# Cross-attention key/value phase: max-score matmuls interleaved into the projection groups, and scratch DMAs for V and the rotary tables merged

A Trainium2 kernel in raw Bass, reviewed for correctness before it was run.

## The reference

~~~python
import numpy as np
import jax
import jax.numpy as jnp
def _softmax(x, axis=-1):
    return jax.nn.softmax(x, axis=axis)
def _gelu(x):
    return jax.nn.gelu(x, approximate=True)
def _silu(x):
    return jax.nn.silu(x)
def _sigmoid(x):
    return jax.nn.sigmoid(x)
def _layernorm(x, axis=-1, eps=1e-05):
    m = jnp.mean(x, axis=axis, keepdims=True)
    v = jnp.var(x, axis=axis, keepdims=True)
    return (x - m) / jnp.sqrt(v + eps)
def _scatter_add(tgt, idx, src, axis=0):
    return tgt.at[idx].add(src)
def _segment_sum(src, seg, n):
    return jax.ops.segment_sum(src, seg, n)
kernel_name = 'mk_perceiver_d1_seqx_r2_62171c'
def setup_inputs(seed: int=0):
    np.random.seed(seed)
    _w = jnp.asarray
    def _rec_inputs():
        import jax
        import jax.numpy as jnp
        _rk = jax.random.key(seed)
        x = -0.0002928 + 1 * jax.random.normal(jax.random.fold_in(_rk, 1), (1, 512, 512), jnp.float32)
        _lenS = 512 - jax.random.randint(jax.random.fold_in(_rk, 7), (1,), 0, max(1, 512 // 4) + 1, jnp.int32)
        _lenS2 = 8192 - jax.random.randint(jax.random.fold_in(_rk, 8), (1,), 0, max(1, 8192 // 4) + 1, jnp.int32)
        _ctx_1024P = jax.random.normal(jax.random.fold_in(_rk, 11), (1, 16, 512), jnp.float32)
        _ctx_1024c = jax.random.dirichlet(jax.random.fold_in(_rk, 511), 0.3 * jnp.ones((16,), jnp.float32), (1, 8192))
        _ctx_1024t = jnp.einsum('bsk,bkd->bsd', _ctx_1024c, _ctx_1024P)
        _ctx_1024t = _ctx_1024t * jax.lax.rsqrt(jnp.mean(jnp.square(_ctx_1024t)) + 1e-12) * 0.953939
        ctx_1024 = 4.13588e-05 + 0.999923 * (_ctx_1024t + 0.3 * jax.random.normal(jax.random.fold_in(_rk, 611), (1, 8192, 512), jnp.float32))
        itok_BxS_0_4095 = jax.random.randint(jax.random.fold_in(_rk, 12), (1, 512), 0, 2048, jnp.int32)
        itok_BxS2_1_4095 = jax.random.randint(jax.random.fold_in(_rk, 13), (1, 8192), 1, 2048, jnp.int32)
        return (x, ctx_1024, itok_BxS_0_4095, itok_BxS2_1_4095)
    x, ctx_1024, itok_BxS_0_4095, itok_BxS2_1_4095 = _rec_inputs()
    def _L0_xattn_setup():
        import jax, jax.numpy as jnp
        import numpy as np
        N_EMBED = 512
        N_HEAD = 16
        HEAD_DIM = N_EMBED // N_HEAD
        ROPE_BASE = 10000.0
        def rotate_half(x):
            x1, x2 = jnp.split(x, 2, axis=-1)
            return jnp.concatenate((-x2, x1), axis=-1)
        def rope_cos_sin(position_ids):
            inv_freq = 1.0 / ROPE_BASE ** (jnp.arange(0, HEAD_DIM, 2, dtype=jnp.float32) / HEAD_DIM)
            freqs = position_ids.astype(jnp.float32)[:, :, None] * inv_freq[None, None, :]
            emb = jnp.concatenate((freqs, freqs), axis=-1)
            return (jnp.cos(emb), jnp.sin(emb))
        def apply_rope(x, cos, sin):
            cos = cos[:, None, :, :]
            sin = sin[:, None, :, :]
            return x * cos + rotate_half(x) * sin
        key = jax.random.key(seed)
        ks = jax.random.split(key, 10)
        B, Tx, Ty = (4, 512, 1024)
        x = jax.random.normal(ks[0], (B, Tx, N_EMBED), dtype=jnp.float32)
        y = jax.random.normal(ks[1], (B, Ty, N_EMBED), dtype=jnp.float32)
        x_pos = jnp.sort(jax.random.randint(ks[2], (B, Tx), 0, 2048), axis=-1)
        y_pos = jnp.sort(jax.random.randint(ks[3], (B, Ty), 0, 2048), axis=-1)
        s = 1.0 / np.sqrt(N_EMBED)
        W_q = jax.random.normal(ks[4], (N_EMBED, N_EMBED), dtype=jnp.float32) * s
        b_q = jnp.zeros((N_EMBED,), dtype=jnp.float32)
        W_kv = jax.random.normal(ks[5], (N_EMBED, 2 * N_EMBED), dtype=jnp.float32) * s
        b_kv = jnp.zeros((2 * N_EMBED,), dtype=jnp.float32)
        W_o = jax.random.normal(ks[6], (N_EMBED, N_EMBED), dtype=jnp.float32) * s
        b_o = jnp.zeros((N_EMBED,), dtype=jnp.float32)
        return {'x': x, 'y': y, 'W_q': W_q, 'b_q': b_q, 'W_kv': W_kv, 'b_kv': b_kv, 'W_o': W_o, 'b_o': b_o, 'x_pos': x_pos, 'y_pos': y_pos}
    _L0_xattn_all = _L0_xattn_setup()
    _L0_xattn_in = {k: v for k, v in _L0_xattn_all.items() if k in ('W_q', 'b_q', 'W_kv', 'b_kv', 'W_o', 'b_o')}
    del _L0_xattn_all
    def _L0_attn_setup():
        import jax, jax.numpy as jnp
        import numpy as np
        import math
        RIEMANN_ZEROS_IM = (14.134725142, 21.022039639, 25.01085758, 30.424876126, 32.935061588, 37.586178159, 40.918719012, 43.327073281, 48.005150881, 49.773832478, 52.970321478, 56.446247697, 59.347044003, 60.831778525, 65.112544048, 67.079810529, 69.546401711, 72.067157674, 75.704690699, 77.144840069, 79.33737502, 82.910380854, 84.735492981, 87.425274613, 88.809111208, 92.491899271, 94.651344041, 95.870634228, 98.831194218, 101.317851006, 103.72553804, 105.446623052)
        D_MODEL = 512
        N_HEADS = 16
        D_HEAD = D_MODEL // N_HEADS
        N_PAIRS = D_HEAD // 2
        _gamma = np.asarray(RIEMANN_ZEROS_IM[:N_PAIRS], dtype=np.float32)
        INV_FREQ = jnp.asarray(1.0 / (_gamma / _gamma[0]))
        def _rotate(x, cos, sin):
            x1 = x[..., 0::2]
            x2 = x[..., 1::2]
            rx1 = x1 * cos - x2 * sin
            rx2 = x1 * sin + x2 * cos
            return jnp.stack([rx1, rx2], axis=-1).reshape(x.shape)
        key = jax.random.key(seed)
        k1, k2, k3 = jax.random.split(key, 3)
        b, n = (4, 1024)
        x = jax.random.normal(k1, (b, n, D_MODEL), dtype=jnp.float32)
        w_qkv = jax.random.normal(k2, (D_MODEL, 3 * D_MODEL), dtype=jnp.float32) / math.sqrt(D_MODEL)
        w_o = jax.random.normal(k3, (D_MODEL, D_MODEL), dtype=jnp.float32) / math.sqrt(D_MODEL)
        log_scale = jnp.zeros((N_HEADS,), dtype=jnp.float32)
        return {'x': x, 'w_qkv': w_qkv, 'w_o': w_o, 'log_scale': log_scale}
    _L0_attn_all = _L0_attn_setup()
    _L0_attn_in = {k: v for k, v in _L0_attn_all.items() if k in ('w_qkv', 'w_o', 'log_scale')}
    del _L0_attn_all
    def _L0_ffn_setup():
        import jax, jax.numpy as jnp
        import numpy as np
        TOPK = 4
        key = jax.random.key(seed)
        ks = jax.random.split(key, 9)
        B, T, D = (4, 1024, 512)
        E, H = (32, 128)
        HS = H * TOPK
        s = lambda k, shape, fan: jax.random.normal(k, shape, dtype=jnp.float32) / np.sqrt(fan)
        return {'x': jax.random.normal(ks[0], (B, T, D), dtype=jnp.float32), 'router_w': s(ks[1], (E, D), D), 'router_bias': jnp.zeros((E,), dtype=jnp.float32), 'gate_w': s(ks[2], (E, H, D), D), 'up_w': s(ks[3], (E, H, D), D), 'down_w': s(ks[4], (E, D, H), H), 'sgate_w': s(ks[5], (HS, D), D), 'sup_w': s(ks[6], (HS, D), D), 'sdown_w': s(ks[7], (D, HS), HS)}
    _L0_ffn_all = _L0_ffn_setup()
    _L0_ffn_in = {k: v for k, v in _L0_ffn_all.items() if k in ('router_w', 'router_bias', 'gate_w', 'up_w', 'down_w', 'sgate_w', 'sup_w', 'sdown_w')}
    del _L0_ffn_all
    return {'x': x, 'ctx_1024': ctx_1024, 'itok_BxS_0_4095': itok_BxS_0_4095, 'itok_BxS2_1_4095': itok_BxS2_1_4095, 'L0_xattn_W_q': _L0_xattn_in['W_q'], 'L0_xattn_b_q': _L0_xattn_in['b_q'], 'L0_xattn_W_kv': _L0_xattn_in['W_kv'], 'L0_xattn_b_kv': _L0_xattn_in['b_kv'], 'L0_xattn_W_o': _L0_xattn_in['W_o'], 'L0_xattn_b_o': _L0_xattn_in['b_o'], 'L0_attn_w_qkv': _L0_attn_in['w_qkv'], 'L0_attn_w_o': _L0_attn_in['w_o'], 'L0_attn_log_scale': _L0_attn_in['log_scale'], 'L0_ffn_router_w': _L0_ffn_in['router_w'], 'L0_ffn_router_bias': _L0_ffn_in['router_bias'], 'L0_ffn_gate_w': _L0_ffn_in['gate_w'], 'L0_ffn_up_w': _L0_ffn_in['up_w'], 'L0_ffn_down_w': _L0_ffn_in['down_w'], 'L0_ffn_sgate_w': _L0_ffn_in['sgate_w'], 'L0_ffn_sup_w': _L0_ffn_in['sup_w'], 'L0_ffn_sdown_w': _L0_ffn_in['sdown_w']}
def reference(x, ctx_1024, itok_BxS_0_4095, itok_BxS2_1_4095, L0_xattn_W_q, L0_xattn_b_q, L0_xattn_W_kv, L0_xattn_b_kv, L0_xattn_W_o, L0_xattn_b_o, L0_attn_w_qkv, L0_attn_w_o, L0_attn_log_scale, L0_ffn_router_w, L0_ffn_router_bias, L0_ffn_gate_w, L0_ffn_up_w, L0_ffn_down_w, L0_ffn_sgate_w, L0_ffn_sup_w, L0_ffn_sdown_w):
    import jax
    import jax.numpy as jnp
    def _L0_xattn_ref(x, y, W_q, b_q, W_kv, b_kv, W_o, b_o, x_pos, y_pos):
        import jax, jax.numpy as jnp
        import numpy as np
        N_EMBED = 512
        N_HEAD = 16
        HEAD_DIM = N_EMBED // N_HEAD
        ROPE_BASE = 10000.0
        def rotate_half(x):
            x1, x2 = jnp.split(x, 2, axis=-1)
            return jnp.concatenate((-x2, x1), axis=-1)
        def rope_cos_sin(position_ids):
            inv_freq = 1.0 / ROPE_BASE ** (jnp.arange(0, HEAD_DIM, 2, dtype=jnp.float32) / HEAD_DIM)
            freqs = position_ids.astype(jnp.float32)[:, :, None] * inv_freq[None, None, :]
            emb = jnp.concatenate((freqs, freqs), axis=-1)
            return (jnp.cos(emb), jnp.sin(emb))
        def apply_rope(x, cos, sin):
            cos = cos[:, None, :, :]
            sin = sin[:, None, :, :]
            return x * cos + rotate_half(x) * sin
        B, Tx, C = x.shape
        Ty = y.shape[1]
        q = x @ W_q + b_q
        kv = y @ W_kv + b_kv
        k, v = jnp.split(kv, 2, axis=-1)
        q = q.reshape(B, Tx, N_HEAD, HEAD_DIM).transpose(0, 2, 1, 3)
        k = k.reshape(B, Ty, N_HEAD, HEAD_DIM).transpose(0, 2, 1, 3)
        v = v.reshape(B, Ty, N_HEAD, HEAD_DIM).transpose(0, 2, 1, 3)
        cos_q, sin_q = rope_cos_sin(x_pos)
        cos_k, sin_k = rope_cos_sin(y_pos)
        q = apply_rope(q, cos_q, sin_q)
        k = apply_rope(k, cos_k, sin_k)
        scale = 1.0 / np.sqrt(HEAD_DIM)
        scores = jnp.einsum('bhqd,bhkd->bhqk', q, k) * scale
        attn = jax.nn.softmax(scores, axis=-1)
        out = jnp.einsum('bhqk,bhkd->bhqd', attn, v)
        out = out.transpose(0, 2, 1, 3).reshape(B, Tx, C)
        return out @ W_o + b_o
    def _L0_attn_ref(x, w_qkv, w_o, log_scale):
        import jax, jax.numpy as jnp
        import numpy as np
        import math
        RIEMANN_ZEROS_IM = (14.134725142, 21.022039639, 25.01085758, 30.424876126, 32.935061588, 37.586178159, 40.918719012, 43.327073281, 48.005150881, 49.773832478, 52.970321478, 56.446247697, 59.347044003, 60.831778525, 65.112544048, 67.079810529, 69.546401711, 72.067157674, 75.704690699, 77.144840069, 79.33737502, 82.910380854, 84.735492981, 87.425274613, 88.809111208, 92.491899271, 94.651344041, 95.870634228, 98.831194218, 101.317851006, 103.72553804, 105.446623052)
        D_MODEL = 512
        N_HEADS = 16
        D_HEAD = D_MODEL // N_HEADS
        N_PAIRS = D_HEAD // 2
        _gamma = np.asarray(RIEMANN_ZEROS_IM[:N_PAIRS], dtype=np.float32)
        INV_FREQ = jnp.asarray(1.0 / (_gamma / _gamma[0]))
        def _rotate(x, cos, sin):
            x1 = x[..., 0::2]
            x2 = x[..., 1::2]
            rx1 = x1 * cos - x2 * sin
            rx2 = x1 * sin + x2 * cos
            return jnp.stack([rx1, rx2], axis=-1).reshape(x.shape)
        b, n, d = x.shape
        qkv = (x @ w_qkv).reshape(b, n, 3, N_HEADS, D_HEAD)
        q, k, v = (qkv[:, :, 0], qkv[:, :, 1], qkv[:, :, 2])
        q = q.transpose(0, 2, 1, 3)
        k = k.transpose(0, 2, 1, 3)
        v = v.transpose(0, 2, 1, 3)
        scale = jnp.exp(log_scale)
        pos = jnp.arange(n, dtype=jnp.float32)
        theta = pos[None, None, :, None] * INV_FREQ[None, None, None, :] * scale[None, :, None, None]
        cos, sin = (jnp.cos(theta), jnp.sin(theta))
        q = _rotate(q, cos, sin)
        k = _rotate(k, cos, sin)
        scores = jnp.einsum('bhqd,bhkd->bhqk', q, k) / math.sqrt(D_HEAD)
        causal = jnp.tril(jnp.ones((n, n), dtype=bool))
        scores = jnp.where(causal[None, None], scores, -jnp.inf)
        attn = jax.nn.softmax(scores, axis=-1)
        out = jnp.einsum('bhqk,bhkd->bhqd', attn, v)
        out = out.transpose(0, 2, 1, 3).reshape(b, n, d)
        return out @ w_o
    def _L0_ffn_ref(x, router_w, router_bias, gate_w, up_w, down_w, sgate_w, sup_w, sdown_w):
        import jax, jax.numpy as jnp
        import numpy as np
        TOPK = 4
        B, T, D = x.shape
        flat = x.reshape(B * T, D)
        logits = flat.astype(jnp.float32) @ router_w.T + router_bias
        scores = jax.nn.softmax(logits, axis=-1)
        topk_scores, topk_idx = jax.lax.top_k(scores, TOPK)
        topk_scores = topk_scores / jnp.clip(topk_scores.sum(axis=-1, keepdims=True), 1e-12, None)
        h = jax.nn.silu(jnp.einsum('nd,ehd->neh', flat, gate_w)) * jnp.einsum('nd,ehd->neh', flat, up_w)
        expert_out = jnp.einsum('neh,edh->ned', h, down_w)
        sel = jnp.take_along_axis(expert_out, topk_idx[:, :, None], axis=1)
        out = (sel * topk_scores.astype(flat.dtype)[:, :, None]).sum(axis=1)
        out = out + jax.nn.silu(flat @ sgate_w.T) * (flat @ sup_w.T) @ sdown_w.T
        return out.reshape(B, T, D)
    x = x + _L0_xattn_ref(_layernorm(x, axis=-1), ctx_1024, L0_xattn_W_q, L0_xattn_b_q, L0_xattn_W_kv, L0_xattn_b_kv, L0_xattn_W_o, L0_xattn_b_o, itok_BxS_0_4095, itok_BxS2_1_4095)
    x = x + _L0_attn_ref(_layernorm(x, axis=-1), L0_attn_w_qkv, L0_attn_w_o, L0_attn_log_scale)
    x = x + _L0_ffn_ref(_layernorm(x, axis=-1), L0_ffn_router_w, L0_ffn_router_bias, L0_ffn_gate_w, L0_ffn_up_w, L0_ffn_down_w, L0_ffn_sgate_w, L0_ffn_sup_w, L0_ffn_sdown_w)
    return x
_drawn_inputs = setup_inputs
def setup_inputs(seed=0):
    import zlib
    import numpy as np
    out = dict(_drawn_inputs(seed))
    spreads = {'L0_xattn_b_q': (0.0, 0.419),
     'L0_xattn_b_kv': (0.0, 0.1),
     'L0_xattn_b_o': (0.0, 0.1),
     'L0_attn_log_scale': (0.0, 0.1),
     'L0_ffn_router_bias': (0.0, 0.1)}
    factors = {}
    for name, (base, spread) in spreads.items():
        noise = np.random.default_rng([zlib.crc32(name.encode()), seed]).standard_normal(out[name].shape)
        drawn = base * np.exp(spread * noise) if base else spread * noise
        out[name] = jnp.asarray(drawn.astype(out[name].dtype))
    for name, factor in factors.items():
        out[name] = (out[name] * factor).astype(out[name].dtype)
    return out
~~~

## The kernel before

This version passed the check below.

Parts that the change does not touch are left out, as marked.

~~~python
import math
from contextlib import ExitStack
import concourse.bass as bass
from concourse import mybir
F32 = mybir.dt.float32
F32R = mybir.dt.float32r
I32 = mybir.dt.int32
ALU = mybir.AluOpType
ACT = mybir.ActivationFunctionType
AX = mybir.AxisListType.X
T = 512
D = 512
NKEY = 8192
NCH = 16
NE = 36
SCALE = 1.0 / math.sqrt(32.0)
EPS = 1e-5
MAGIC = 12582912.0
INV2PI = 0.15915494309189535
P2A = 6.28125
P2B = 0.0019350051879882812
P2C = 3.019915981956753e-07
HALF_PI = 1.5707963267948966
NEG = -1.0e30
class Engine:
    def __init__(self, e, sem):
        self.e, self.sem, self.n, self.seen = e, sem, 0, {}
    def wait(self, *marks):
        for m in marks:
            if m is None:
# ... lines 31 to 35 left out
            if self.seen.get(id(sem), 0) < value:
                self.e.wait_ge(sem, value)
                self.seen[id(sem)] = value
    def sig(self, ins):
        self.n += 1
        ins.then_inc(self.sem, 1)
        return (self.sem, self.n)
    def last(self):
        return (self.sem, self.n) if self.n else None
class Lane:
    def __init__(self, sem):
        self.sem, self.n = sem, 0
    def dma(self, q, out, in_):
        out, in_ = (a.bitcast(F32) if a.dtype == F32R else a for a in (out, in_))
        q.e.dma_start(out, in_).then_inc(self.sem, 16)
        self.n += 16
        return (self.sem, self.n)
def build(nc, A, out):
    top = ExitStack()
    with top:
        def sem(name):
            return top.enter_context(nc.semaphore(name))
        PE = Engine(nc.tensor, sem("pe_done"))
        DV = Engine(nc.vector, sem("dve_done"))
        AC = Engine(nc.scalar, sem("act_done"))
        PL = Engine(nc.gpsimd, sem("pool_done"))
        SP = Engine(nc.sync, sem("sp_done"))
        lanes = []
        def lane(name):
            lanes.append(Lane(sem(name)))
            return lanes[-1]
        def stack():
            st = ExitStack()
            def sb(name, shape, dt=F32):
                return st.enter_context(nc.sbuf_tensor(name, shape, dt))
            return st, sb
        def barrier():
            marks = [x.last() for x in (PE, DV, AC, PL)] + [(l.sem, l.n) for l in lanes if l.n]
            for x in (PE, DV, AC, PL, SP):
                x.wait(marks)
        def split(src, hi, lo, ready, free=None, lo_engine=None):
            AC.wait(ready, free)
            m = AC.sig(nc.scalar.copy(hi, src))
            x = lo_engine or DV
            x.wait(ready, free, m)
            return x.sig(x.e.tensor_tensor(lo, src, hi.bitcast(F32), ALU.subtract))
        def mm3(o, lh, ll, rh, rl, nk, first=True, last=True):
            for k in range(nk):
                nc.tensor.matmul(o, lh(k), rh(k), start=first and k == 0, stop=False)
                nc.tensor.matmul(o, lh(k), rl(k), start=False, stop=False)
                ins = nc.tensor.matmul(o, ll(k), rh(k), start=False, stop=last and k == nk - 1)
            return ins
        kscr = nc.dram_tensor("kscr", (4, NCH, 2, 128, 512), F32, kind="Internal").ap()
        vscr = nc.dram_tensor("vscr", (4, NCH, 128, 4, 128), F32, kind="Internal").ap()
        cscr = nc.dram_tensor("cscr", (8, 2, 2, 16, 2, 512), F32, kind="Internal").ap()
        wscr = nc.dram_tensor("wscr", (NE, 512), F32, kind="Internal").ap()
        PS = top.enter_context(nc.psum_tensor("PS", [128, 8, 512], F32))
        base, sbp = stack()
        ident = sbp("ident", [128, 128])
        cst = sbp("cst", [128, 48])
        ones = sbp("ones", [128, 32])
        X = sbp("X", [128, 4, 512])
        st6 = sbp("st6", [128, 4, 6])
        mv = sbp("mv", [128, 4, 2])
        rstd = sbp("rstd", [128, 4])
        epst = sbp("epst", [128, 1])
        l_c = lane("l_const")
        l_a = lane("l_a")
        l_b = lane("l_b")
        l_w = lane("l_w")
        t_const = l_c.dma(SP, ident[:, :], A["c_ident"])
        t_const = l_c.dma(SP, cst[:, :], A["cst"])
        t_x = l_a.dma(SP, X[:, :, :], A["x"].rearrange("o (t p) d -> p (o t) d", p=128))
        t_ones = DV.sig(nc.vector.memset(ones[:, :], 1.0))
        t_eps = DV.sig(nc.vector.memset(epst[:, :], EPS))
        def layernorm_T(src, xn, hT, lT, ready, free=None):
            DV.wait(ready)
            for t in range(4):
                m = DV.sig(nc.vector.bn_stats(st6[:, t, :], src[:, t, :]))
            DV.wait(m)
            for t in range(4):
                m = DV.sig(nc.vector.bn_aggr(mv[:, t, :], st6[:, t, :]))
            AC.wait(m, t_eps)
            m = AC.sig(nc.scalar.activation(rstd[:, :], mv[:, :, 1], ACT.Sqrt, bias=epst[:, 0:1]))
            DV.wait(m)
            m = DV.sig(nc.vector.reciprocal(rstd[:, :], rstd[:, :]))
            DV.wait(m, free)
            norm = []
            for t in range(4):
                norm.append(DV.sig(nc.vector.tensor_scalar(xn[:, t, :], src[:, t, :], mv[:, t, 0:1], rstd[:, t:t + 1],
                                                           ALU.subtract, ALU.mult)))
            return transpose_split(lambda t, c: xn[:, t, c * 128:(c + 1) * 128], hT, lT, norm, free)
        def transpose_split(blk, hT, lT, ready, free=None):
            PE.wait(ready, t_const, free)
            tr = []
# ... lines 131 to 140 left out
        ql = sbc("ql", [128, 4, 512], F32R)
        mpart = sbc("mpart", [128, 16, 4, NCH])
        s1, sb1 = stack()
        Wh = sb1("Wh", [128, 4, 1024], F32R)
        Wl = sb1("Wl", [128, 4, 1024], F32R)
        Qbd = sb1("Qbd", [128, 16, 512], F32R)
        t_qbd0 = PL.sig(nc.gpsimd.memset(Qbd[:, :, :].bitcast(F32), 0.0))
        p0, sb0 = stack()
        wq = sb0("wq", [128, 4, 512])
# ... lines 150 to 155 left out
        red = sb0("red", [128, 1536])
        cs3 = sb0("cs3", [128, 3, 1536])
        xn = sb0("xn", [128, 4, 512])
        xh = sb0("xh", [128, 4, 512], F32R)
# ... lines 160 to 162 left out
        for b in range(8):
            tp = l_b.dma(AC, posi[16 * b:16 * b + 16, 0:1024],
                         A["pos_k"][0:1, b * 1024:(b + 1) * 1024].to_broadcast([16, 1024]))
        tp = l_b.dma(AC, posi[:, 1024:1536], A["pos_q"].to_broadcast([128, 512]))
        t_wq = l_w.dma(SP, wkv[:, :, :], A["wkv"].rearrange("(k p) n -> p k n", p=128))
        def sincos(a, n_, r, cosv, sinv, ready):
            done = []
            for shift, dst in ((0.0, sinv), (0.25, cosv)):
                DV.wait(ready, done)
                m = DV.sig(nc.vector.tensor_scalar(n_, a, INV2PI, shift, ALU.mult, ALU.add))
                DV.wait(m)
                m = DV.sig(nc.vector.tensor_scalar(n_, n_, MAGIC, MAGIC, ALU.add, ALU.subtract))
                DV.wait(m)
                m = DV.sig(nc.vector.scalar_tensor_tensor(r, n_, -P2A, a, ALU.mult, ALU.add))
                for part in (P2B, P2C):
                    DV.wait(m)
                    m = DV.sig(nc.vector.scalar_tensor_tensor(r, n_, -part, r, ALU.mult, ALU.add))
                if shift:
                    DV.wait(m)
                    m = DV.sig(nc.vector.tensor_scalar(r, r, HALF_PI, None, ALU.add))
                DV.wait(m)
                m = DV.sig(nc.vector.tensor_scalar(r, r, 3.1415925, -3.1415925, ALU.min, ALU.max))
                AC.wait(m)
                done.append(AC.sig(nc.scalar.activation(dst, r, ACT.Sin)))
            return done
        t_q = layernorm_T(X, xn, xh, xl, t_x)
        DV.wait(tp, t_const)
        m = DV.sig(nc.vector.tensor_copy(ang[:, :], posi[:, :]))
        DV.wait(m)
        m = DV.sig(nc.vector.tensor_scalar(ang[:, :], ang[:, :], cst[:, 0:1], None, ALU.mult))
        t_cs = sincos(ang[:, :], nn[:, :], red[:, :], cs3[:, 0, :], cs3[:, 1, :], m)
        DV.wait(t_cs)
        t_neg = DV.sig(nc.vector.tensor_scalar(cs3[:, 2, 0:1024], cs3[:, 1, 0:1024], -1.0, None, ALU.mult))
        t_sgn = DV.sig(nc.vector.tensor_scalar(cs3[:, 2, 1024:1536], cs3[:, 1, 1024:1536], cst[:, 1:2], None, ALU.mult))
        SP.wait(t_cs, t_neg)
        for s in range(2):
            for hf in range(2):
                for t, src in ((0, 0), (1, 2 - s)):
                    for b in range(8):
                        t_cscr = l_c.dma(SP, cscr[b, hf, s, :, t, :], cs3[16 * b:16 * b + 16, src, hf * 512:(hf + 1) * 512])
        t_wqs = split(wq[:, :, :], wqh[:, :, :], wql[:, :, :], t_wq)
        t_wkv = split(wkv[:, :, :], Wh[:, :, :], Wl[:, :, :], t_wq)
        PE.wait(t_q, t_wqs)
        ev = []
        for g in range(4):
            ins = mm3(PS[:, 4 + g, :], lambda k: wqh[:, k, g * 128:(g + 1) * 128], lambda k: wql[:, k, g * 128:(g + 1) * 128],
                      lambda k: xh[:, k, :], lambda k: xl[:, k, :], 4)
            m = PE.sig(ins)
            AC.wait(m)
            if g == 0:
                AC.wait(t_wqs)
            ev.append(AC.sig(nc.scalar.activation(wq[:, g, :], PS[:, 4 + g, :], ACT.Identity, bias=cst[:, 8 + g:9 + g])))
        def swap(q, ln, dst, src):
            for hd in range(4):
                ln.dma(q, dst[32 * hd:32 * hd + 16, :, :], src[32 * hd + 16:32 * hd + 32, :, :])
                m_ = ln.dma(q, dst[32 * hd + 16:32 * hd + 32, :, :], src[32 * hd:32 * hd + 16, :, :])
            return m_
        SP.wait(ev, t_q)
        t_sw = swap(SP, l_b, xn, wq)
        cosq, sinq = cs3[:, 0, 1024:1536], cs3[:, 2, 1024:1536]
        DV.wait(ev, t_cs, t_sgn, t_sw)
        for g in range(4):
            a = DV.sig(nc.vector.tensor_tensor(wq[:, g, :], wq[:, g, :], cosq, ALU.mult))
            b = DV.sig(nc.vector.tensor_tensor(xn[:, g, :], xn[:, g, :], sinq, ALU.mult))
            DV.wait(a, b)
            m = DV.sig(nc.vector.tensor_tensor(wq[:, g, :], wq[:, g, :], xn[:, g, :], ALU.add))
        t_qs = split(wq[:, :, :], qh[:, :, :], ql[:, :, :], m)
        DV.wait(t_qs, t_qbd0)
        for hd in range(4):
            r = slice(32 * hd, 32 * hd + 32)
            t_qbd = DV.sig(nc.vector.tensor_copy(Qbd[r, hd::4, :], qh[r, :, :].bitcast(F32)))
        barrier()
        p0.close()
        s1b, sbx = stack()
        y = [sbx(f"y{i}", [128, 4, 512]) for i in range(1)]
        yh = [sbx(f"yh{i}", [128, 4, 512], F32R) for i in range(2)]
        yl = [sbx(f"yl{i}", [128, 4, 512], F32R) for i in range(2)]
        kr = sbx("kr", [128, 4, 512])
        ks = sbx("ks", [128, 4, 512])
        kh = [sbx(f"kh{i}", [128, 4, 512], F32R) for i in range(2)]
        kl = sbx("kl", [128, 4, 512], F32R)
        vo = [sbx(f"vo{i}", [128, 4, 512]) for i in range(1)]
        cs = [sbx(f"cs{i}", [128, 2, 512]) for i in range(2)]
        l_y = lane("l_y")
        l_cs = lane("l_cs")
        l_sw = lane("l_sw")
        l_ko = lane("l_ko")
        l_vo = lane("l_vo")
        yin, yhm, ylm, csm = {}, {}, {}, {}
        k_use, kh_out, kl_out, v_out, rope_done, khm = {}, {}, {}, {}, {}, {}
        maxfree = [None] * 3
        pairs = [0]
        bank = [0, [None, None]]
        def load_y(c):
            if c >= NCH:
                return
            SP.wait(yhm.get(c - 1), ylm.get(c - 1), rope_done.get(c - 2))
            yin[c] = l_y.dma(SP, y[0][:, :, :], A["y"][c].rearrange("p (k n) -> p k n", k=4))
            for r in range(4):
                csm[c] = l_cs.dma(SP, cs[c % 2][32 * r:32 * r + 32, :, :],
                                  cscr[c // 2, c % 2].rearrange("s f t n -> (s f) t n"))
        def split_y(c):
            if c >= NCH:
                return
            AC.wait(yin[c], k_use.get(c - 2))
            yhm[c] = AC.sig(nc.scalar.copy(yh[c % 2][:, :, :], y[0][:, :, :]))
            PL.wait(yin[c], k_use.get(c - 2), yhm[c])
            ylm[c] = PL.sig(nc.gpsimd.tensor_tensor(yl[c % 2][:, :, :], y[0][:, :, :], yh[c % 2][:, :, :].bitcast(F32),
                                                    ALU.subtract))
        def max_pair(c, i):
            h, qp = i // 2, i % 2
            g = h // 4
            b = pairs[0] % 3
            pairs[0] += 1
            PE.wait(khm[c], maxfree[b])
            for t in range(2):
                qt = 2 * qp + t
                ins = nc.tensor.matmul(PS[:, 2 * b + t, :], Qbd[:, h, qt * 128:(qt + 1) * 128], kh[c % 2][:, g, :],
                                       start=True, stop=True)
            m = PE.sig(ins)
            DV.wait(m)
            maxfree[b] = DV.sig(nc.vector.tensor_reduce(mpart[:, h, 2 * qp:2 * qp + 2, c], PS[:, 2 * b:2 * b + 2, :],
                                                        AX, ALU.max))
            return m
        max_last = {}
        load_y(0)
        split_y(0)
        load_y(1)
        for c in range(NCH + 1):
            todo = [(c - 1, i) for i in range(32)] if c >= 1 else []
            kev = []
            if c < NCH:
                split_y(c + 1)
                for u in range(8):
                    b = bank[0] % 2
                    bank[0] += 1
                    PE.wait(yhm[c], ylm[c], bank[1][b])
                    H, L = yh[c % 2], yl[c % 2]
                    if u < 4:
                        ins = mm3(PS[:, 6 + b, :], lambda k: Wh[:, k, u * 128:(u + 1) * 128],
                                  lambda k: Wl[:, k, u * 128:(u + 1) * 128], lambda k: H[:, k, :], lambda k: L[:, k, :], 4)
                    else:
                        j = u - 4
                        ins = mm3(PS[:, 6 + b, :], lambda k: H[:, k, j * 128:(j + 1) * 128],
                                  lambda k: L[:, k, j * 128:(j + 1) * 128], lambda k: Wh[:, k, 512:1024],
                                  lambda k: Wl[:, k, 512:1024], 4)
                    m = PE.sig(ins)
                    k_use[c] = m
                    AC.wait(m)
                    if u < 4:
                        AC.wait(rope_done.get(c - 1))
                        m = AC.sig(nc.scalar.activation(kr[:, u, :], PS[:, 6 + b, :], ACT.Identity,
                                                        bias=cst[:, 12 + u:13 + u]))
                        kev.append(m)
                    else:
                        AC.wait(v_out.get(c - 1))
                        m = AC.sig(nc.scalar.copy(vo[0][:, u - 4, :], PS[:, 6 + b, :]))
                        vlast = m
                    bank[1][b] = m
                    if u == 3:
                        SP.wait(kev)
                        t_sw = swap(SP, l_sw, ks, kr)
                        PL.wait(kev, csm[c])
                        cosb = cs[c % 2][:, 0, :]
                        sinb = cs[c % 2][:, 1, :]
                        for g in range(4):
                            a = PL.sig(nc.gpsimd.tensor_tensor(kr[:, g, :], kr[:, g, :], cosb, ALU.mult)) if 0 else None
                        PL.wait(t_sw)
                        for g in range(4):
                            a = PL.sig(nc.gpsimd.tensor_tensor(kr[:, g, :], kr[:, g, :], cosb, ALU.mult))
                            b_ = PL.sig(nc.gpsimd.tensor_tensor(ks[:, g, :], ks[:, g, :], sinb, ALU.mult))
                        PL.wait(a, b_)
                        t_rope = PL.sig(nc.gpsimd.tensor_tensor(kr[:, :, :], kr[:, :, :], ks[:, :, :], ALU.add))
                    for _ in range(4):
                        if todo:
                            max_last[c - 1] = max_pair(*todo.pop(0))
                SP.wait(vlast)
                for g in range(4):
                    v_out[c] = l_vo.dma(SP, vscr[g, c], vo[0][:, :, g * 128:(g + 1) * 128])
                AC.wait(t_rope, max_last.get(c - 2), kh_out.get(c - 2))
                khm[c] = AC.sig(nc.scalar.copy(kh[c % 2][:, :, :], kr[:, :, :]))
                PL.wait(khm[c], kl_out.get(c - 1))
                rope_done[c] = PL.sig(nc.gpsimd.tensor_tensor(kl[:, :, :], kr[:, :, :], kh[c % 2][:, :, :].bitcast(F32),
                                                              ALU.subtract))
                load_y(c + 2)
                SP.wait(khm[c])
                kh_out[c] = l_ko.dma(SP, kscr[:, c, 0].rearrange("g p n -> p g n"), kh[c % 2][:, :, :])
                SP.wait(rope_done[c])
                kl_out[c] = l_ko.dma(SP, kscr[:, c, 1].rearrange("g p n -> p g n"), kl[:, :, :])
                kh_out[c] = kl_out[c]
            else:
                for x in todo:
                    max_pair(*x)
        barrier()
        s1b.close()
        s1.close()
        s2, sb2 = stack()
        OTh = sbc("OTh", [128, 4, 512], F32R)
        OTl = sbc("OTl", [128, 4, 512], F32R)
        Qs = sb2("Qs", [128, 16, 512], F32R)
        nm = sb2("nm", [128, 16, 4])
        nmT = sb2("nmT", [16, 512], F32R)
        kp = [sb2(f"kp{i}", [128, 4, 512], F32R) for i in range(3)]
        vt = [sb2(f"vt{i}", [128, 4, 128]) for i in range(3)]
        P = [sb2(f"P{i}", [128, 4, 512]) for i in range(4)]
        acc = [sb2(f"acc{i}", [128, 4, 512]) for i in range(2)]
        rec = sb2("rec", [128, 512])
        on = sb2("on", [128, 512])
        l_q = lane("l_q")
        l_k = [lane(f"l_k{i}") for i in range(3)]
        l_v = [lane(f"l_v{i}") for i in range(3)]
        def stack_rows(q, ln, dst, parts):
            for i, src in enumerate(parts):
                for hd in range(4):
                    m_ = ln.dma(q, dst[32 * i:32 * i + 32, hd::4, :], src[32 * hd:32 * hd + 32, :, :])
            return m_
        t_qst = stack_rows(SP, l_q, Qs, (qh, ql, qh))
        m = DV.sig(nc.vector.tensor_reduce(nm[:, :, :], mpart[:, :, :, :], AX, ALU.max, negate=True))
        PE.wait(m)
        for qt in range(4):
            ins = nc.tensor.transpose(PS[0:16, 0, qt * 128:(qt + 1) * 128], nm[:, :, qt], ident[:, :])
        m = PE.sig(ins)
        AC.wait(m)
        t_nmT = AC.sig(nc.scalar.copy(nmT[:, :], PS[0:16, 0, :]))
        SP.wait(t_nmT)
        t_qst = l_q.dma(SP, Qs[96:97, :, :], nmT[:, :])
        for i in range(3):
            t_k1 = PL.sig(nc.gpsimd.memset(kp[i][96:97, :, :].bitcast(F32), 1.0))
        NB = 4 * NCH
        kin, vin, qk_use, pv_use = {}, {}, {}, {}
        def load_k(n):
            if n >= NB:
                return
            g, c = n // NCH, n % NCH
            i = n % 3
            SP.wait(pv_use.get(n - 3), qk_use.get(n - 3))
            for r, hl in ((0, 0), (1, 0), (2, 1)):
                kin[n] = l_k[i].dma(SP, kp[i][32 * r:32 * r + 32, :, :], kscr[g, c, hl].rearrange("(h d) n -> d h n", h=4))
            vin[n] = l_v[i].dma(SP, vt[i][:, :, :], vscr[g, c])
        for n in range(2):
            load_k(n)
        spfree = [t_nmT, None, None]
        npair = 0
        Pfree = {}
        expm = {}
        accm = {}
        O, DEN = PS[:, 6, :], PS[:, 7, :]
        ofree = None
        LAG = 2
        total = NB * 4
        PE.wait(t_qst, t_k1, t_ones)
        accw = [None, None]
        def on_pe(kt):
            return kt % 8 == 7
        for s in range(total + LAG):
            if s < total:
                n, j = s // 4, s % 4
                g, kt = s // 64, s % 64
                if j == 2:
                    load_k(n + 2)
                PE.wait(kin[n])
                for pr in range(2):
                    b = npair % 3
                    npair += 1
                    PE.wait(spfree[b])
                    for i in range(2):
                        hd = 2 * pr + i
                        ins = nc.tensor.matmul(PS[:, 2 * b + i, :], kp[n % 3][0:97, hd, j * 128:(j + 1) * 128],
                                               Qs[0:97, 4 * g + hd, :], start=True, stop=True)
                    m = PE.sig(ins)
                    if j == 3:
# ... lines 434 to 437 left out
                if not on_pe(kt):
                    a = acc[g % 2]
                    DV.wait(expm[s, 0], expm[s, 1])
                    if kt == 0:
                        DV.wait(accw[g % 2])
                        accm[s] = DV.sig(nc.vector.tensor_copy(a[:, :, :], P[s % 4][:, :, :]))
                    else:
                        DV.wait(DV.last())
                        accm[s] = DV.sig(nc.vector.tensor_tensor(a[:, :, :], a[:, :, :], P[s % 4][:, :, :], ALU.add))
                    acclast = accm[s]
            if s >= LAG:
                z = s - LAG
                n, j = z // 4, z % 4
                g, kt = z // 64, z % 64
                PE.wait(vin[n], expm[z, 0], expm[z, 1])
                if kt == 0:
                    PE.wait(ofree)
                for hd in range(4):
                    ins = nc.tensor.matmul(PS[32 * hd:32 * hd + 32, 6, :], vt[n % 3][:, j, 32 * hd:32 * hd + 32],
                                           P[z % 4][:, hd, :], start=kt == 0, stop=kt == 63)
                if on_pe(kt):
# ... lines 459 to 462 left out
                if kt == 63:
                    PE.wait(accm[64 * g + 62])
                    for hd in range(4):
                        ins = nc.tensor.matmul(PS[32 * hd:32 * hd + 32, 7, :], ones[:, :], acc[g % 2][:, hd, :],
                                               start=False, stop=True)
                    accw[g % 2] = m = PE.sig(ins)
                    DV.wait(m)
                    m = DV.sig(nc.vector.reciprocal(rec[:, :], DEN))
                    DV.wait(m)
                    ofree = m = DV.sig(nc.vector.tensor_tensor(on[:, :], O, rec[:, :], ALU.mult))
                    DV.wait(m)
                    m = DV.sig(nc.vector.tensor_scalar(on[:, :], on[:, :], cst[:, 16 + g:17 + g], None, ALU.add))
# ... lines 475 to 480 left out
        p3, sb3 = stack()
        def project(wname, OH, OL, extra, tagn):
            st, sbq = stack()
            w = sbq(f"w{tagn}", [128, 4, 512])
# ... lines 485 to 488 left out
            if extra is not None:
                bo = sbq(f"bo{tagn}", [128, 512])
                tb = l_c.dma(SP, bo[:, :], A[extra].to_broadcast([128, 512]))
            PE.wait(split(w[:, :, :], wh[:, :, :], wl[:, :, :], t))
            for qt in range(4):
                ins = mm3(PS[:, qt, :], lambda k: OH[:, k, qt * 128:(qt + 1) * 128], lambda k: OL[:, k, qt * 128:(qt + 1) * 128],
                          lambda k: wh[:, k, :], lambda k: wl[:, k, :], 4)
                m_ = PE.sig(ins)
                DV.wait(m_)
# ... lines 498 to 513 left out
        m = AC.sig(nc.scalar.activation(ex[:, :], cst[:, 4:8], ACT.Exp))
        t_i = l_a.dma(SP, n2[:, 0, :], A["c_pos"].to_broadcast([128, 512]))
        DV.wait(t_i)
        a = DV.sig(nc.vector.tensor_scalar(r2[:, 0, :], n2[:, 0, :], cst[:, 2:3], None, ALU.mult))
        DV.wait(a, m)
        for g in range(4):
            m = DV.sig(nc.vector.tensor_scalar(ang2[:, g, :], r2[:, 0, :], ex[:, g:g + 1], None, ALU.mult))
        t2 = sincos(ang2[:, :, :], n2[:, :, :], r2[:, :, :], cs2[:, 0, :, :], cs2[:, 1, :, :], m)
        DV.wait(t2)
        t_cs2 = DV.sig(nc.vector.tensor_scalar(cs2[:, 1, :, :], cs2[:, 1, :, :], cst[:, 1:2], None, ALU.mult))
        barrier()
        sx.close()
        sy, sbz = stack()
        QK = [sbz(f"QK{i}", [128, 16, 512], F32R) for i in range(2)]
# ... lines 528 to 538 left out
        qkl = sbw("qkl", [128, 4, 512], F32R)
        t_mask = l_c.dma(SP, mask[:, :], A["c_mask"])
        t_xT = layernorm_T(X, xn2, xh2, xl2, t_x)
        use = None
        qks = None
        for part in range(3):
# ... lines 545 to 549 left out
            for u in range(4):
                PE.wait(use)
                o = PS[:, 4 + u, :]
                if part < 2:
                    ins = mm3(o, lambda k: w3h[:, k, u * 128:(u + 1) * 128], lambda k: w3l[:, k, u * 128:(u + 1) * 128],
                              lambda k: xh2[:, k, :], lambda k: xl2[:, k, :], 4)
                else:
                    ins = mm3(o, lambda k: xh2[:, k, u * 128:(u + 1) * 128], lambda k: xl2[:, k, u * 128:(u + 1) * 128],
                              lambda k: w3h[:, k, :], lambda k: w3l[:, k, :], 4)
                m = PE.sig(ins)
                AC.wait(m, qks)
                evs.append(AC.sig(nc.scalar.copy((qk if part < 2 else V2)[:, u, :], o)))
            use = [m] + evs
            if part < 2:
                SP.wait(evs, qks)
                t = swap(SP, l_b, xn2, qk)
                DV.wait(t, evs, t_cs2)
                a = DV.sig(nc.vector.tensor_tensor(qk[:, :, :], qk[:, :, :], cs2[:, 0, :, :], ALU.mult))
                b = DV.sig(nc.vector.tensor_tensor(xn2[:, :, :], xn2[:, :, :], cs2[:, 1, :, :], ALU.mult))
                DV.wait(a, b)
                m = DV.sig(nc.vector.tensor_tensor(qk[:, :, :], qk[:, :, :], xn2[:, :, :], ALU.add))
                m = split(qk[:, :, :], qkh[:, :, :], qkl[:, :, :], m, qks)
                SP.wait(m)
                t_st = stack_rows(SP, l_q, QK[part], (qkh, qkl, qkh) if part == 0 else (qkh, qkh, qkl))
                qks = [m, t_st]
        barrier()
# ... lines 576 to 578 left out
        PT = [sb4(f"PT{i}", [128, 4, 128]) for i in range(3)]
# ... lines 580 to 587 left out
        for s in range(len(units) + 2):
            if s < len(units):
                qt, h = units[s]
                w = 128 * (qt + 1)
                S_ = PS[:, s % 3, 0:w]
                PE.wait(mk.get(("e", s - 3)))
                m = PE.sig(nc.tensor.matmul(S_, QK[0][0:96, h, qt * 128:(qt + 1) * 128], QK[1][0:96, h, 0:w],
                                            start=True, stop=True))
                DV.wait(m, t_mask)
                dg = PS[:, s % 3, w - 128:w]
# ... lines 598 to 600 left out
                DV.wait(m)
                m = DV.sig(nc.vector.tensor_scalar(nb[:, s:s + 1], mx[:, s:s + 1], -SCALE, None, ALU.mult))
                AC.wait(m, mk.get(("t", s - 3)))
                mk["e", s] = AC.sig(nc.scalar.activation(Pm[s % 3][:, 0:w], S_, ACT.Exp, bias=nb[:, s:s + 1], scale=SCALE,
                                                         accum_out=sm[:, qt, h:h + 1]))
            if 1 <= s < len(units) + 1:
# ... lines 607 to 612 left out
                mk["t", z] = PE.sig(ins)
                x, cp = (AC, nc.scalar.copy) if z % 2 else (DV, nc.vector.tensor_copy)
                x.wait(mk["t", z], mk.get(("v", z - 3)))
                mk["c", z] = x.sig(cp(PT[z % 3][:, 0:qt + 1, :],
                                      PS[:, 3 + z % 3, 0:128 * (qt + 1)].rearrange("p (j n) -> p j n", n=128)))
            if s >= 2:
# ... lines 619 to 621 left out
                PE.wait(mk["c", z])
                if h == 0 and qt >= 2:
                    PE.wait(t_at[qt - 2])
                for j in range(qt + 1):
                    ins = nc.tensor.matmul(o, PT[z % 3][:, j, :], V2[:, j, h * 32:(h + 1) * 32], start=j == 0, stop=j == qt)
                mk["v", z] = m = PE.sig(ins)
                if h == 15:
# ... lines 629 to 631 left out
                    t_at.append(DV.sig(nc.vector.tensor_tensor(
                        at[:, qt, :].rearrange("p (h d) -> p h d", d=32),
                        PS[:, 6 + qt % 2, :].rearrange("p (h d) -> p h d", d=32),
                        ri[:, qt, :].rearrange("p (h o) -> p h o", o=1).to_broadcast([128, 16, 32]), ALU.mult)))
        barrier()
        OT2h = sb4("OT2h", [128, 4, 512], F32R)
        OT2l = sb4("OT2l", [128, 4, 512], F32R)
        t = transpose_split(lambda t_, c: at[:, t_, c * 128:(c + 1) * 128], OT2h, OT2l, t_at)
        PE.wait(t)
        st, t_x = project("w_o", OT2h, OT2l, None, "s")
# ... lines 642 to 661 left out
        t_rw = l_w.dma(SP, rw[:, :, :], A["router_w"].rearrange("(k p) n -> p k n", p=128))
        t_rw = l_w.dma(SP, rb[:, :], A["router_b"].to_broadcast([128, 32]))
        t_xT = layernorm_T(X, xn3, xh3, xl3, t_x)
        t_wT0 = PL.sig(nc.gpsimd.memset(wT[:, :], 1.0))
        PE.wait(split(rw[:, :, :], rwh[:, :, :], rwl[:, :, :], t_rw), t_xT)
        for t in range(4):
            ins = mm3(PS[:, 4, t * 32:(t + 1) * 32], lambda k: xh3[:, k, t * 128:(t + 1) * 128],
                      lambda k: xl3[:, k, t * 128:(t + 1) * 128], lambda k: rwh[:, k, :], lambda k: rwl[:, k, :], 4)
        m = PE.sig(ins)
        DV.wait(m)
        for t in range(4):
            m = DV.sig(nc.vector.tensor_tensor(lg[:, t, :], PS[:, 4, t * 32:(t + 1) * 32], rb[:, :], ALU.add))
        DV.wait(m)
        m = DV.sig(nc.vector.tensor_reduce(col[:, :, 0], lg[:, :, :], AX, ALU.max, negate=True))
        AC.wait(m)
        for t in range(4):
# ... lines 678 to 682 left out
        for t in range(4):
            m = DV.sig(nc.vector.tensor_scalar(sc[:, t, :], sc[:, t, :], col[:, t, 2:3], None, ALU.mult))
        DV.wait(m)
        for t in range(4):
# ... lines 687 to 699 left out
        DV.wait(m)
        m = DV.sig(nc.vector.tensor_tensor(rp[:, :, :], rp[:, :, :], sc[:, :, :], ALU.mult))
        DV.wait(m)
        for t in range(4):
            m = DV.sig(nc.vector.tensor_scalar(rp[:, t, :], rp[:, t, :], col[:, t, 1:2], None, ALU.mult))
        PE.wait(m)
        for t in range(4):
# ... lines 707 to 710 left out
        SP.wait(m)
        t_ws = l_c.dma(SP, wscr, wT[:, :])
        barrier()
        W = [sbm(f"We{i}", [128, 1536]) for i in range(3)]
# ... lines 715 to 717 left out
        sg = [sbm(f"sg{i}", [128, 512]) for i in range(2)]
        hf_ = [sbm(f"hf{i}", [128, 512]) for i in range(2)]
        hh = [sbm(f"hh{i}", [128, 512], F32R) for i in range(2)]
        hl_ = [sbm(f"hl{i}", [128, 512], F32R) for i in range(2)]
        l_e = [lane(f"l_e{i}") for i in range(3)]
        win, es, gu, dn, hm, sgm, um = {}, {}, {}, {}, {}, {}, {}
        def load_e(e):
            if e >= NE:
                return
            SP.wait(es.get(e - 3), hm.get(e - 3))
            l_e[e % 3].dma(SP, W[e % 3][:, :], A["w_e"][e])
            win[e] = l_e[e % 3].dma(SP, wb[e % 3][:, :], wscr[e:e + 1, :].to_broadcast([128, 512]))
        def split_e(e):
            if e < NE:
                es[e] = split(W[e % 3][:, :], Eh[e % 3][:, :], El[e % 3][:, :], win[e], dn.get(e - 3), PL)
        for e in range(3):
            load_e(e)
        split_e(0)
        for e in range(NE + 1):
            if e < NE:
                split_e(e + 1)
                H, L = Eh[e % 3], El[e % 3]
                PE.wait(es[e])
                marks = []
                for i in range(2):
                    PE.wait(um.get(e - 2))
                    ins = mm3(PS[:, 4 + 2 * (e % 2) + i, :],
                              lambda k: H[:, i * 512 + k * 128:i * 512 + (k + 1) * 128],
                              lambda k: L[:, i * 512 + k * 128:i * 512 + (k + 1) * 128],
                              lambda k: xh3[:, k, :], lambda k: xl3[:, k, :], 4)
                    marks.append(PE.sig(ins))
                G, U = PS[:, 4 + 2 * (e % 2), :], PS[:, 5 + 2 * (e % 2), :]
                AC.wait(marks[0], hm.get(e - 2))
                sgm[e] = AC.sig(nc.scalar.activation(sg[e % 2][:, :], G, ACT.Silu))
                DV.wait(sgm[e], marks[1], hm.get(e - 2))
                um[e] = m = DV.sig(nc.vector.tensor_tensor(hf_[e % 2][:, :], sg[e % 2][:, :], U, ALU.mult))
                DV.wait(m, win[e])
                m = DV.sig(nc.vector.tensor_tensor(hf_[e % 2][:, :], hf_[e % 2][:, :], wb[e % 3][:, :], ALU.mult))
                hm[e] = split(hf_[e % 2][:, :], hh[e % 2][:, :], hl_[e % 2][:, :], m, dn.get(e - 2))
                load_e(e + 3)
            if e >= 1:
                z = e - 1
                PE.wait(hm[z])
                H, L = Eh[z % 3][:, 1024:1536], El[z % 3][:, 1024:1536]
                for t in range(4):
                    ins = mm3(PS[:, t, :], lambda k: hh[z % 2][:, t * 128:(t + 1) * 128],
                              lambda k: hl_[z % 2][:, t * 128:(t + 1) * 128], lambda k: H, lambda k: L, 1,
                              first=z == 0, last=z == NE - 1)
                dn[z] = PE.sig(ins)
        DV.wait(dn[NE - 1])
# ... lines 768 to 775 left out
INV_FREQ = None
def kernel(**inputs):
# ... lines 778 to 781 left out
    I = {k: np.asarray(v) for k, v in inputs.items()}
    f = np.float32
    ar = {}
    ar["x"] = I["x"]
    ar["y"] = np.ascontiguousarray(I["ctx_1024"][0].reshape(NCH, 512, 4, 128).transpose(0, 3, 2, 1)).reshape(NCH, 128, 2048)
    ar["pos_q"] = I["itok_BxS_0_4095"]
    ar["pos_k"] = I["itok_BxS2_1_4095"]
# ... lines 789 to 828 left out
    for name, a in ar.items():
        a = np.ascontiguousarray(a)
        feed["in_" + name] = a
        A[name] = nc.dram_tensor("in_" + name, a.shape, _mybir.dt.from_np(a.dtype), kind="ExternalInput").ap()
    out = nc.dram_tensor("out_0", (1, 512, 512), _mybir.dt.float32, kind="ExternalOutput").ap()
# ... lines 834 to 837 left out
~~~

## The change

The change keeps TensorE evenly fed in the chunk loop. It spreads the 32 max-score pairs of the previous chunk through the three-pass projection matmuls, using a `between` callback after each of the first three k steps, instead of issuing four in a burst. It also cuts DMA count: each rotary table goes to DRAM in one transfer instead of eight and comes back as one broadcast load instead of four. V is stored once per chunk in a layout that is sliced by head group on reload.

~~~diff
--- before.py
+++ after.py
@@ -78,16 +78,18 @@
             m = AC.sig(nc.scalar.copy(hi, src))
             x = lo_engine or DV
             x.wait(ready, free, m)
             return x.sig(x.e.tensor_tensor(lo, src, hi.bitcast(F32), ALU.subtract))
-        def mm3(o, lh, ll, rh, rl, nk, first=True, last=True):
+        def mm3(o, lh, ll, rh, rl, nk, first=True, last=True, between=None):
             for k in range(nk):
                 nc.tensor.matmul(o, lh(k), rh(k), start=first and k == 0, stop=False)
                 nc.tensor.matmul(o, lh(k), rl(k), start=False, stop=False)
                 ins = nc.tensor.matmul(o, ll(k), rh(k), start=False, stop=last and k == nk - 1)
+                if between and k < nk - 1:
+                    between()
             return ins
         kscr = nc.dram_tensor("kscr", (4, NCH, 2, 128, 512), F32, kind="Internal").ap()
-        vscr = nc.dram_tensor("vscr", (4, NCH, 128, 4, 128), F32, kind="Internal").ap()
+        vscr = nc.dram_tensor("vscr", (NCH, 128, 4, 512), F32, kind="Internal").ap()
         cscr = nc.dram_tensor("cscr", (8, 2, 2, 16, 2, 512), F32, kind="Internal").ap()
         wscr = nc.dram_tensor("wscr", (NE, 512), F32, kind="Internal").ap()
         PS = top.enter_context(nc.psum_tensor("PS", [128, 8, 512], F32))
         base, sbp = stack()
@@ -197,10 +199,9 @@
         SP.wait(t_cs, t_neg)
         for s in range(2):
             for hf in range(2):
                 for t, src in ((0, 0), (1, 2 - s)):
-                    for b in range(8):
-                        t_cscr = l_c.dma(SP, cscr[b, hf, s, :, t, :], cs3[16 * b:16 * b + 16, src, hf * 512:(hf + 1) * 512])
+                    t_cscr = l_c.dma(SP, cscr[:, hf, s, :, t, :], cs3[:, src, hf * 512:(hf + 1) * 512])
         t_wqs = split(wq[:, :, :], wqh[:, :, :], wql[:, :, :], t_wq)
         t_wkv = split(wkv[:, :, :], Wh[:, :, :], Wl[:, :, :], t_wq)
         PE.wait(t_q, t_wqs)
         ev = []
@@ -257,11 +258,11 @@
             if c >= NCH:
                 return
             SP.wait(yhm.get(c - 1), ylm.get(c - 1), rope_done.get(c - 2))
             yin[c] = l_y.dma(SP, y[0][:, :, :], A["y"][c].rearrange("p (k n) -> p k n", k=4))
-            for r in range(4):
-                csm[c] = l_cs.dma(SP, cs[c % 2][32 * r:32 * r + 32, :, :],
-                                  cscr[c // 2, c % 2].rearrange("s f t n -> (s f) t n"))
+            csm[c] = l_cs.dma(SP, cs[c % 2][:, :, :],
+                              cscr[c // 2, c % 2].rearrange("s f t n -> (s f) (t n)").rearrange("(r p) m -> r p m", r=1)
+                              .to_broadcast([4, 32, 1024]))
         def split_y(c):
             if c >= NCH:
                 return
             AC.wait(yin[c], k_use.get(c - 2))
@@ -297,16 +298,20 @@
                     b = bank[0] % 2
                     bank[0] += 1
                     PE.wait(yhm[c], ylm[c], bank[1][b])
                     H, L = yh[c % 2], yl[c % 2]
+                    def between():
+                        if todo:
+                            max_last[c - 1] = max_pair(*todo.pop(0))
                     if u < 4:
                         ins = mm3(PS[:, 6 + b, :], lambda k: Wh[:, k, u * 128:(u + 1) * 128],
-                                  lambda k: Wl[:, k, u * 128:(u + 1) * 128], lambda k: H[:, k, :], lambda k: L[:, k, :], 4)
+                                  lambda k: Wl[:, k, u * 128:(u + 1) * 128], lambda k: H[:, k, :], lambda k: L[:, k, :], 4,
+                                  between=between)
                     else:
                         j = u - 4
                         ins = mm3(PS[:, 6 + b, :], lambda k: H[:, k, j * 128:(j + 1) * 128],
                                   lambda k: L[:, k, j * 128:(j + 1) * 128], lambda k: Wh[:, k, 512:1024],
-                                  lambda k: Wl[:, k, 512:1024], 4)
+                                  lambda k: Wl[:, k, 512:1024], 4, between=between)
                     m = PE.sig(ins)
                     k_use[c] = m
                     AC.wait(m)
                     if u < 4:
@@ -324,22 +329,17 @@
                         t_sw = swap(SP, l_sw, ks, kr)
                         PL.wait(kev, csm[c])
                         cosb = cs[c % 2][:, 0, :]
                         sinb = cs[c % 2][:, 1, :]
-                        for g in range(4):
-                            a = PL.sig(nc.gpsimd.tensor_tensor(kr[:, g, :], kr[:, g, :], cosb, ALU.mult)) if 0 else None
                         PL.wait(t_sw)
                         for g in range(4):
                             a = PL.sig(nc.gpsimd.tensor_tensor(kr[:, g, :], kr[:, g, :], cosb, ALU.mult))
                             b_ = PL.sig(nc.gpsimd.tensor_tensor(ks[:, g, :], ks[:, g, :], sinb, ALU.mult))
                         PL.wait(a, b_)
                         t_rope = PL.sig(nc.gpsimd.tensor_tensor(kr[:, :, :], kr[:, :, :], ks[:, :, :], ALU.add))
-                    for _ in range(4):
-                        if todo:
-                            max_last[c - 1] = max_pair(*todo.pop(0))
+                    between()
                 SP.wait(vlast)
-                for g in range(4):
-                    v_out[c] = l_vo.dma(SP, vscr[g, c], vo[0][:, :, g * 128:(g + 1) * 128])
+                v_out[c] = l_vo.dma(SP, vscr[c], vo[0][:, :, :])
                 AC.wait(t_rope, max_last.get(c - 2), kh_out.get(c - 2))
                 khm[c] = AC.sig(nc.scalar.copy(kh[c % 2][:, :, :], kr[:, :, :]))
                 PL.wait(khm[c], kl_out.get(c - 1))
                 rope_done[c] = PL.sig(nc.gpsimd.tensor_tensor(kl[:, :, :], kr[:, :, :], kh[c % 2][:, :, :].bitcast(F32),
@@ -397,9 +397,9 @@
             i = n % 3
             SP.wait(pv_use.get(n - 3), qk_use.get(n - 3))
             for r, hl in ((0, 0), (1, 0), (2, 1)):
                 kin[n] = l_k[i].dma(SP, kp[i][32 * r:32 * r + 32, :, :], kscr[g, c, hl].rearrange("(h d) n -> d h n", h=4))
-            vin[n] = l_v[i].dma(SP, vt[i][:, :, :], vscr[g, c])
+            vin[n] = l_v[i].dma(SP, vt[i][:, :, :], vscr[c][:, :, g * 128:(g + 1) * 128])
         for n in range(2):
             load_k(n)
         spfree = [t_nmT, None, None]
         npair = 0
~~~

## The check

The check is the build for the chip, then a run in the instruction-level simulator with its race detector on. The run must end, and the outputs must be finite and agree with the reference within bounds. The ways it can end:

A. it passes
B. a data race: two accesses to the same memory (SBUF, PSUM or DRAM) that nothing orders, a PSUM bank conflict among them
C. a semaphore race: a wait that different increments can meet, or an increment or clear that is not ordered with a wait and can change what the wait sees
D. deadlock or hang: instructions wait on each other for ever, whether the build finds the cycle, the simulator stops, or the run times out
E. NaN or inf turns up in an output or on the way
F. wrong values: finite, but they differ from the reference by more than the check allows
G. a read of memory that was never written or still holds another tile's data, or an access out of bounds
H. the build refuses the kernel: no space, an operand or instruction that the hardware rules do not allow, or a check of the builder such as low-precision accumulation
I. the chip stops the program with an error

## The review, before the run

**Interleaved PSUM groups.** `mm3` now leaves a group open in `PS[:, 6 + b, :]` while `max_pair` issues `start=True` matmuls. Those go to `PS[:, 2 * b + t, :]` with b in 0..2, so banks 0–5. The projection uses banks 6 and 7. By the Trainium skill's PSUM page, a first matmul clears bits only in its own 2 KiB bank, so the open sum survives. The unchanged phase 2 already keeps bank 6 open across 64 key tiles while score matmuls start groups elsewhere.

**Counts.** `k < nk - 1` with nk = 4 gives three calls, and the trailing `between()` gives a fourth. Eight u values give 32, the length of `todo`. The last pair of chunk c-1 therefore still sets `max_last[c - 1]` inside trip c. `AC.wait(t_rope, max_last.get(c - 2), ...)` finds the finished mark before `kh[c % 2]` is overwritten. At c = 0 `todo` is empty. At c = 16 the else branch drains the list directly.

**Semaphore order on PE.** `max_pair` calls `PE.sig` right after its own second matmul. The projection's `PE.sig(ins)` comes after the whole `mm3`, and no callback follows the last k. Count order therefore equals program order.

**Deadlock.** In trip c, PE now waits for `khm[c-1]` after three matmuls of u = 0, with bank 6 open.
- On ScalarE that copy sits before every chunk c evacuation.
- It needs `t_rope` of c-1 (PL, the swap on SP, `kev` of c-1), `max_last[c-3]` and `kh_out[c-3]`. None needs PE work from chunk c.
- `maxfree` needs only VectorE, whose queue here holds only reduces.

No cycle was found.

**Closures.** `between` reads `todo` and `c` during the same trip. `max_pair` has its own local `b`, so the bank index in the loop is not disturbed.

**V scratch.** The write `vscr[c]` and `vo[0][:, :, :]` are both [128, 4, 512]. The read `vscr[c][:, :, g * 128:(g + 1) * 128]` is [128, 4, 128], the same elements as the old `vscr[g, c]`. `SP.wait(vlast)` orders the evacuations before the store. `AC.wait(v_out.get(c - 1))` guards reuse of `vo`, and `barrier()` covers lane `l_vo` before the reload.

**Rotary write.** SBUF partition p = 16b + f. `cscr[:, hf, s, :, t, :]` flattens (8, 16) in the same order, so rows match. Eight DMAs cover every hf, s, t, and `SP.wait(t_cs, t_neg)` is unchanged. The `barrier()` before `p0.close()` orders them before the loads.

**Rotary read.** `(s f) (t n)` merges cleanly: the s stride is 16 × 1024 and the t stride is 512. The broadcast [4, 32, 1024] gives partition 32r + p row p, as the four old loads did. One DMA now increments `l_cs` by 16, and `csm[c]` records 16(c+1). Loads for two chunks could already be outstanding on that lane, so the wait pattern is no weaker. Reuse of `cs[c % 2]` is still held by `rope_done.get(c - 2)`.

**Dead code.** The removed `if 0 else None` loop issued nothing.

**Least trusted place.** The two sides of the merged rotary DMAs differ in shape: (8, 16, 512) against (128, 512), and (128, 2, 512) against (4, 32, 1024). Element counts agree: 65,536 and 131,072. Each SBUF side as written steps partitions only in dim 0. `Qs[96:97, :, :]` from `nmT[:, :]` already passed with unlike ranks, though only by a unit dimension. The DMA page chooses the engine count from each side's own slowest dim, which implies that the sides may be split differently. A strict builder shape check, or one that resplits the partition dim, is the remaining risk. The leading broadcast of 4 limits that load to at most four engines, which costs speed only.

**Numerics.** The operand order within each sum is unchanged.

Chances: A 82%, B 3%, C 2%, D 2%, E 1%, F 3%, G 1%, H 5%, I 1%.

Forecast: A

## The result

The version failed with a semaphore race.

~~~text
SemaphoreRace: Pool (I-420) waits for semaphore $110 l_cs >= 16, which can be met by SP (I-328) (incremented it to 16) and also by SP (I-337) (incremented it to 32): on hardware the wait may pass after either.
~~~

## The repair

A later version passed the same check. Against the failing version:

~~~diff
--- before.py
+++ after.py
@@ -239,33 +239,33 @@
         yh = [sbx(f"yh{i}", [128, 4, 512], F32R) for i in range(2)]
         yl = [sbx(f"yl{i}", [128, 4, 512], F32R) for i in range(2)]
         kr = sbx("kr", [128, 4, 512])
         ks = sbx("ks", [128, 4, 512])
         kh = [sbx(f"kh{i}", [128, 4, 512], F32R) for i in range(2)]
         kl = sbx("kl", [128, 4, 512], F32R)
         vo = [sbx(f"vo{i}", [128, 4, 512]) for i in range(1)]
         cs = [sbx(f"cs{i}", [128, 2, 512]) for i in range(2)]
         l_y = lane("l_y")
-        l_cs = lane("l_cs")
+        l_cs = [lane(f"l_cs{i}") for i in range(2)]
         l_sw = lane("l_sw")
         l_ko = lane("l_ko")
         l_vo = lane("l_vo")
         yin, yhm, ylm, csm = {}, {}, {}, {}
         k_use, kh_out, kl_out, v_out, rope_done, khm = {}, {}, {}, {}, {}, {}
         maxfree = [None] * 3
         pairs = [0]
         bank = [0, [None, None]]
         def load_y(c):
             if c >= NCH:
                 return
             SP.wait(yhm.get(c - 1), ylm.get(c - 1), rope_done.get(c - 2))
             yin[c] = l_y.dma(SP, y[0][:, :, :], A["y"][c].rearrange("p (k n) -> p k n", k=4))
-            csm[c] = l_cs.dma(SP, cs[c % 2][:, :, :],
+            csm[c] = l_cs[c % 2].dma(SP, cs[c % 2][:, :, :],
                               cscr[c // 2, c % 2].rearrange("s f t n -> (s f) (t n)").rearrange("(r p) m -> r p m", r=1)
                               .to_broadcast([4, 32, 1024]))
         def split_y(c):
             if c >= NCH:
                 return
             AC.wait(yin[c], k_use.get(c - 2))
             yhm[c] = AC.sig(nc.scalar.copy(yh[c % 2][:, :, :], y[0][:, :, :]))
             PL.wait(yin[c], k_use.get(c - 2), yhm[c])
             ylm[c] = PL.sig(nc.gpsimd.tensor_tensor(yl[c % 2][:, :, :], y[0][:, :, :], yh[c % 2][:, :, :].bitcast(F32),
~~~

## Why

**The fault.** All rotary-table loads share one lane, `l_cs`, and two of them can be in flight together. `load_y(c)` issues `csm[c] = l_cs.dma(SP, cs[c % 2][:, :, :],` after `SP.wait(yhm.get(c - 1), ylm.get(c - 1), rope_done.get(c - 2))`. That wait orders the load after chunk c-2 has finished with the same `cs` buffer. Nothing in it comes after a wait for `csm[c - 1]`. `yhm` and `ylm` come from the y load, which is on another lane.

**Order of events.**
1. Before the loop, `load_y(0)` issues the first cs load. `Lane.dma` records 16 for `csm[0]`.
2. `split_y(0)` follows, then `load_y(1)`. SP waits only for `yhm[0]` and `ylm[0]`, then issues the second cs load, recorded as 32.
3. In trip c = 0, at u = 3, Pool executes `PL.wait(kev, csm[c])`, which waits for `l_cs` to reach 16.

Each load adds 16 in all, and nothing in the code orders the two completions. If increments of the second load help to fill the count, `l_cs >= 16` does not by itself show that `cs[0]` is complete. Pool then multiplies by `cosb` and `sinb` from that buffer. By the values, I-328 is the load of chunk 0 and I-337 that of chunk 1. The message says exactly this: either increment may be the one that meets `>= 16`.

The pattern is not special to the first trip. For c from 0 to 14, Pool waits for 16(c + 1), and the load of chunk c + 1 is issued without waiting for that of chunk c.

**The repair.** `l_cs = [lane(f"l_cs{i}") for i in range(2)]` and `l_cs[c % 2].dma(...)` give each `cs` buffer its own semaphore. The next load on a lane is chunk c + 2, and its `SP.wait` includes `rope_done[c]`. Pool signals `rope_done[c]` after its own `PL.wait(kev, csm[c])`. The earlier load has therefore been waited for before the later one is issued, so each lane has at most one load in flight. This is a cure, and it leaves the overlap of the two loads intact. `lane()` also appends both to `lanes`, so `barrier()` still covers them.

The two changed places work together, and the repair contains nothing else. The interleaved `between` matmuls, the new `vscr` layout, the merged `cscr` write and the broadcast access pattern all stay in the version that passed.

**What is not settled.** The version before the change had the same `SP.wait`: four loads per chunk on one `l_cs`, a wait for 64 in the first trip, and the next four loads issued without waiting for the first four. It passed. Two things differ. There, one later load brought only 16 of the awaited 64, so it could not reach the value alone. Also, each old load had 32 partitions as its outer dimension, where the new one has a leading broadcast of 4. Neither the message nor the runs show which difference made the checker speak.

## On a chip

No harm and no chip run is shown; the Trainium skill's DMA page reports stale data on trn2 when two DMAs in flight share one semaphore. It also says that a load from SP on k engines has 16 − k added at once, so if the leading 4 of the broadcast makes k = 4, two issued loads add 12 + 12 = 24, and `l_cs >= 16` alone does not show that any data has landed. Each table load is issued well ahead of its use.

## The review in hindsight

The step that failed is "Loads for two chunks could already be outstanding on that lane, so the wait pattern is no weaker." The review found a condition for the race. It then excused it because the earlier version, which had passed, had it too. It never asked whether `l_cs >= 16` can be met only by the load of chunk 0.

Writing out the first trip would have answered that: two loads of 16, no wait on `csm[0]` in `load_y(1)`, and a Pool wait for 16. The next sentence in the review, on `rope_done.get(c - 2)`, covers reuse of the buffer and not identity of the increment.

The comparison also left out the arithmetic. Before, one later load brought only 16 of the awaited 64. Merging four loads into one lets a single later load reach the awaited value alone.

A second slip is that the limit to four engines "costs speed only". Fewer engines also means more of the 16 is added before any data has landed. The review put its remaining risk on shapes and gave C 2%.

## What to carry to other kernels

For every DMA semaphore, list the transfers that can be in flight at one time and ask whether a later one can supply any part of the count that a wait expects from an earlier one. With double-buffered loads, give each buffer its own completion semaphore, and check that the next load on it is issued only after someone has waited for the previous one. When DMAs are merged or split, redo this count from scratch, because a passed check on the old counts does not carry over to the new ones. On a semaphore shared by two buffers, a dependency that protects each buffer from reuse does not tell their completions apart.
